# A change to a kernel

A Trainium2 kernel in Tile for eight cores. Each change is traced through the code before it is run; then its result is given, and at the end why.

## The inputs

From the reference program:

~~~python
kernel_name = 'mk_decoder_postln_d1_seqx_r8_d9b96c'
~~~

The reference program's inputs, by name, type and shape, before any split over the cores:

~~~text
x: bfloat16 [1, 1024, 128]
ctx_1024: bfloat16 [1, 6404, 128]
L0_attn_U: bfloat16 [128, 32]
L0_xattn_Wq: bfloat16 [128, 128]
L0_xattn_bq: bfloat16 [128]
L0_xattn_Wk: bfloat16 [128, 128]
L0_xattn_bk: bfloat16 [128]
L0_xattn_Wv: bfloat16 [128, 128]
L0_xattn_bv: bfloat16 [128]
L0_xattn_Wo: bfloat16 [128, 128]
L0_xattn_bo: bfloat16 [128]
L0_ffn_clip_x: bfloat16 [1]
L0_ffn_clip_down: bfloat16 [1]
L0_ffn_w_gate: bfloat16 [352, 128]
L0_ffn_w_up: bfloat16 [352, 128]
L0_ffn_w_down: bfloat16 [128, 352]
~~~

## The kernel

This version passes the check below.

~~~python
import math
import concourse.tile as tile
import concourse.bass as bass
from concourse import mybir
from concourse.masks import make_identity
F32 = mybir.dt.float32
BF = mybir.dt.bfloat16
HF = mybir.dt.float16
I32 = mybir.dt.int32
I8 = mybir.dt.int8
ACT = mybir.ActivationFunctionType
ALU = mybir.AluOpType
AX = mybir.AxisListType
T = 1024
D = 128
S = 6404
H = 16
NT = 50
NL = S - NT * 128
FI = 352
EPS = 1e-5
MAGIC = 12582912.0
QMAX = 127.0
LOGIT_SAFE = 60.0
def input_shard_spec():
    return {}
def kernel(tc, ins, outs):
    nc = tc.nc
    x, ctx, U = ins["x"], ins["ctx_1024"], ins["L0_attn_U"]
    out = outs[0]
    groups = [list(range(8))]
    PE, VE, SC, PO, SP = nc.tensor, nc.vector, nc.scalar, nc.gpsimd, nc.sync
    ET = mybir.EngineType
    with tc.sbuf_pool(name="const", bufs=1) as cp, tc.sbuf_pool(name="work", bufs=1) as wp, \
            tc.sbuf_pool(name="roll", bufs=4) as rp, tc.psum_pool(name="psacc", bufs=1) as pa, \
            tc.manual_schedule(engines={ET.PE, ET.Activation, ET.DVE, ET.SP}):
        def st(shape, dt, name, pool=wp, **kw):
            return pool.tile(shape, dt, name=name, **kw)
        xall = st([128, 8, D], BF, "xall")
        x_v = x[0, :, :].rearrange("(p n) d -> p n d", p=128)
        SP.dma_start(out=xall[:, 0:4, :], in_=x_v[:, 0:4, :])
        u_sb = st([D, 32], BF, "u_sb")
        SC.dma_start(out=u_sb[:], in_=U[:, :])
        SP.dma_start(out=xall[:, 4:8, :], in_=x_v[:, 4:8, :])
        wts = {}
        for nm in ("Wk", "Wq", "Wv", "Wo"):
            wts[nm] = st([D, D], BF, nm)
        cols = st([D, 3], BF, "cols")
        ctx_sb = st([128, NT, D], BF, "ctx_sb")
        ctx_v = ctx[0, 0:NT * 128, :].rearrange("(p n) d -> p n d", p=128)
        chunks = [(c * 4, min(4, NT - c * 4)) for c in range((NT + 3) // 4)]
        bo_row = st([1, D], BF, "bo_row")
        clips = st([1, 2], BF, "clips")
        ctx_l = st([32, D], BF, "ctx_l")
        wg_sb = st([128, 3, D], BF, "wg_sb")
        wu_sb = st([128, 3, D], BF, "wu_sb")
        wd_sb = st([D, FI], BF, "wd_sb")
        def load_w(nm):
            SP.dma_start(out=wts[nm][:], in_=ins["L0_xattn_" + nm][:, :])
        def load_col(i, nm):
            SP.dma_start(out=cols[:, i:i + 1], in_=ins["L0_xattn_" + nm][:].unsqueeze(1))
        def load_ctx(a, b):
            SP.dma_start(out=ctx_sb[:, a:b, :], in_=ctx_v[:, a:b, :])
        load_ctx(0, 4)
        load_w("Wk")
        load_w("Wq")
        load_col(0, "bq")
        load_col(1, "bk")
        load_w("Wv")
        load_ctx(4, 12)
        load_ctx(12, 31)
        load_ctx(31, 50)
        load_w("Wo")
        load_col(2, "bv")
        SP.dma_start(out=ctx_l[0:NL, :], in_=ctx[0, NT * 128:S, :])
        SP.dma_start(out=ctx_l[NL:32, :], in_=ctx[0, S - 32:S - NL, :])
        SP.dma_start(out=bo_row[:], in_=ins["L0_xattn_bo"][:].unsqueeze(0))
        SP.dma_start(out=clips[:, 0:1], in_=ins["L0_ffn_clip_x"][:].unsqueeze(0))
        SP.dma_start(out=clips[:, 1:2], in_=ins["L0_ffn_clip_down"][:].unsqueeze(0))
        for w_sb, nm in ((wg_sb, "w_gate"), (wu_sb, "w_up")):
            w = ins["L0_ffn_" + nm]
            SP.dma_start(out=w_sb[:, 0:2, :], in_=w[0:256, :].rearrange("(c p) d -> p c d", p=128))
            SP.dma_start(out=w_sb[0:96, 2, :], in_=w[256:352, :])
        SP.dma_start(out=wd_sb[:], in_=ins["L0_ffn_w_down"][:, :])
        zrow = st([1, 512], BF, "zrow", cp)
        VE.memset(zrow[:], 0.0)
        SC.preload_act_table_set("natural_log_exp_and_others")
        pid_pe = PE.partition_id()
        eps = st([128, 1], F32, "eps", cp)
        VE.memset(eps[:], EPS)
        identb = st([128, 128], BF, "identb", cp)
        make_identity(nc, identb[:])
        ja = st([96, T], BF, "ja")
        VE.memset(ja[:], -1.0)
        xaug = st([128, 8, D + 1], BF, "xaug")
        PO.memset(xaug[:, :, D:D + 1], 1.0)
        pidx = st([128, 4], I32, "pidx", cp)
        PO.iota(pidx[:], pattern=[[0, 4]], base=0, channel_multiplier=1)
        hidx = st([128, 4], I32, "hidx", cp)
        PO.iota(hidx[:], pattern=[[8, 4]], base=0, channel_multiplier=0)
        VE.tensor_scalar(pidx[:], pidx[:], 24, None, op0=ALU.bitwise_and)
        hmask = st([128, 4], F32, "hmask", cp)
        VE.tensor_tensor(hmask[:], pidx[:], hidx[:], op=ALU.is_equal)
        VE.tensor_scalar(hmask[:], hmask[:], 1.0 / math.sqrt(8.0), None, op0=ALU.mult)
        bidx = st([128, H], I32, "bidx", cp)
        PO.iota(bidx[:], pattern=[[-8, H]], base=0, channel_multiplier=1)
        ident = st([128, 128], F32, "ident", cp)
        ones_row = st([1, 128], F32, "ones_row", cp)
        VE.memset(ones_row[:], 1.0)
        for w_sb in (wg_sb, wu_sb):
            PO.memset(w_sb[96:128, 2, :], 1.0)
        pid_ve = VE.partition_id()
        kT = st([128, NT * 128], HF, "kT")
        vt = st([128, NT, H, 32], HF, "vt")
        u3 = st([D, 3, 32], BF, "u3")
        SC.copy(u3[:], u_sb[:].unsqueeze(1).to_broadcast([D, 3, 32]))
        PO.tensor_copy(xaug[:, :, 0:D], xall[:])
        cmat = st([128, 128], BF, "cmat", cp)
        PO.tensor_scalar(cmat[:], identb[:], -1.0 / D, None, op0=ALU.add)
        bcol = st([128, 2], F32, "bcol", cp)
        PO.tensor_copy(bcol[:, 0:2], cols[:, 0:2])
        bqm = st([128, 4], F32, "bqm", cp)
        PO.tensor_scalar(bqm[:], hmask[:], bcol[:, 0:1], None, op0=ALU.mult)
        vt_odd = vt[:].rearrange("p n (a b h) s -> p n a b h s", a=2, b=2)[:, :, :, 1, :, :]
        def vt_const(a, b):
            PO.memset(vt[:, a:b, :, 24:25], 1.0)
            for i in range(2):
                PO.memset(vt_odd[:, a:b, i, :, 0:16], 0.0)
        vt_const(0, 4)
        PO.tensor_copy(ident[:], identb[:])
        for a, b in ((4, 12), (12, 24), (24, 36), (36, NT)):
            vt_const(a, b)
        def weights(v, g):
            return v[..., 16:25] if g % 2 == 0 else v[..., 0:25]
        def acc_rows(h, g):
            return acc[32 * h:32 * h + (9 if g % 2 == 0 else 25), g // 2, :]
        quads = [slice(32 * j, 32 * j + 32) for j in range(4)]
        def prep_chunk(c, tile3):
            t0, n = chunks[c]
            tp = tile3(0, [128, 4, 128], BF, "tp")
            for i in range(n):
                for q in quads:
                    PE.transpose(tp[q, i, :], ctx_sb[:, t0 + i, q], identb[:])
            cT = st([128, 4, 128], BF, "cT", rp)
            VE.tensor_copy(cT[:, 0:n, :], tp[:, 0:n, :])
            key_max(c - 1, kT[:, t0 * 128 - 512:t0 * 128])
            yield 1
            kp = tile3(1, [128, 4, 128], F32, "kp")
            for q in quads:
                PE.matmul(kp[q, 0:n, :], wts["Wk"][:, q], cT[:, 0:n, :], start=True, stop=True)
            VE.tensor_scalar(kT[:, t0 * 128:(t0 + n) * 128], kp[:, 0:n, :], bcol[:, 1:2], None, op0=ALU.add)
            yield 1
            vp = tile3(2, [128, 4, 128], F32, "vp")
            for i in range(n):
                for q in quads:
                    PE.matmul(vp[q, i, :], cT[:, i, q], wts["Wv"][:], start=True, stop=True)
            VE.tensor_copy(vt[:, t0:t0 + n, :, 16:24], vp[:, 0:n, :].rearrange("p n (h d) -> p n h d", d=8))
            yield 1
        kmx = st([128, len(chunks) + 1], F32, "kmx")
        def key_max(c, keys):
            VE.tensor_reduce(kmx[:, c:c + 1], keys, axis=AX.XY if len(keys.shape) == 3 else AX.X, op=ALU.max,
                             apply_absolute_value=True)
        kl = st([128, 4, 32], HF, "kl")
        vl = st([128, H, 32], HF, "vl")
        def norm_stats(src, name, eps=eps):
            stats = st([128, 6], F32, name + "_st")
            VE.bn_stats(stats[:], src)
            mv = st([128, 2], F32, name + "_mv")
            VE.bn_aggr(mv[:], stats[:])
            rstd = st([128, 2], F32, name + "_rs")
            SC.activation(rstd[:, 0:1], mv[:, 1:2], ACT.Ln, bias=eps[:])
            SC.activation(rstd[:, 1:2], rstd[:, 0:1], ACT.Exp, scale=-0.5)
            return mv, rstd
        def layernorm(dst, src, name, eps=eps):
            mv, rstd = norm_stats(src, name, eps)
            cent = st([128, D], F32, name + "_c")
            VE.tensor_scalar(cent[:], src, mv[:, 0:1], None, op0=ALU.subtract)
            VE.tensor_scalar(dst, cent[:], rstd[:, 1:2], None, op0=ALU.mult)
            return cent, rstd
        acc = pa.tile([128, 3, 128], F32, name="acc")
        PE.matmul(acc[:], zrow[:, 0:128], zrow[:, 0:384], start=True, stop=False, skip_group_check=True)
        o2 = acc[:, 2, :]
        x1 = st([128, D], F32, "x1")
        qb = st([128, 4, 128], HF, "qb")
        with tc.psum_pool(name="ps0", bufs=1) as p0:
            def bank(i, shape, dt, name):
                return p0.tile(shape, dt, name=name, tag="b%d" % i)
            xT = st([128, 8, 128], BF, "xT")
            yc = st([128, 8, 32], BF, "yc")
            ysq = st([128, 8, 32], F32, "ysq")
            nn = st([128, 8], F32, "nn")
            p1 = st([128, 8, 128], BF, "p1")
            tps = [bank(i, [128, 4, 128], BF, "xtp%d" % i) for i in range(2)]
            for n in range(4):
                PE.transpose(tps[0][:, n, :], xall[:, n, :], identb[:])
            VE.tensor_copy(xT[:, 0:4, :], tps[0][:])
            otp = bank(2, [128, 128], BF, "otp")
            PE.transpose(otp[:], xall[:, bass.ds(pid_pe, 1), :].rearrange("p a d -> p (a d)"), identb[:])
            for n in range(4):
                PE.transpose(tps[1][:, n, :], xall[:, 4 + n, :], identb[:])
            xoT = st([128, 128], BF, "xoT")
            SC.copy(xoT[:], otp[:])
            SC.copy(xT[:, 4:8, :], tps[1][:])
            yip = bank(5, [96, 128], F32, "yip")
            ycps = [bank(3 + j, [128, 4, 32], F32, "ycp%d" % j) for j in range(2)]
            yps = [bank(6 - 4 * j, [32, 512], F32, "yp%d" % j) for j in range(2)]
            def y_cols(j):
                for n in range(4):
                    PE.matmul(ycps[j][:, n, :], xT[:, 4 * j + n, :], u_sb[:], start=True, stop=True)
                SC.copy(yc[:, 4 * j:4 * j + 4, :], ycps[j][:])
            def y_norm(j):
                VE.tensor_tensor(ysq[:, 4 * j:4 * j + 4, :], yc[:, 4 * j:4 * j + 4, :], yc[:, 4 * j:4 * j + 4, :], op=ALU.mult)
                VE.tensor_reduce(nn[:, 4 * j:4 * j + 4], ysq[:, 4 * j:4 * j + 4, :], axis=AX.X, op=ALU.add, negate=True)
            yi = st([96, 128], BF, "yi")
            ib = st([96, 128], BF, "ib")
            isq = st([96, 128], F32, "isq")
            PE.matmul(yip[:], u3[:], xoT[:], start=True, stop=True)
            VE.tensor_copy(yi[:], yip[:])
            VE.tensor_tensor(isq[:], yi[:], yi[:], op=ALU.mult)
            VE.tensor_copy(ib[:], isq[:])
            VE.tensor_scalar(ib[0:32, :], yi[0:32, :], 2.0, None, op0=ALU.mult)
            VE.tensor_tensor(ib[64:96, :], isq[64:96, :], ib[64:96, :], op=ALU.subtract)
            y_cols(0)
            PE.matmul(yps[0][:], u_sb[:], xT[:, 0:4, :], start=True, stop=True)
            SC.copy(ja[0:32, 0:512], yps[0][:])
            y_norm(0)
            y_cols(1)
            PE.matmul(yps[1][:], u_sb[:], xT[:, 4:8, :], start=True, stop=True)
            SC.copy(ja[0:32, 512:1024], yps[1][:])
            y_norm(1)
            dps = [bank(j, [128, 4, 128], F32, "dp%d" % j) for j in range(2)]
            ap = bank(2, [128, D + 1], F32, "ap")
            wqp = bank(3, [128, 128], F32, "wqp")
            PE.matmul(wqp[:], cmat[:], wts["Wq"][:], start=True, stop=True)
            ctp = bank(5, [128, 4, 128], BF, "ctp")
            apT = bank(3, [128, 128], F32, "apT")
            for n in range(8):
                if n == 4:
                    for i in range(4):
                        PE.transpose(ctp[:, i, :], ctx_sb[:, i, :], identb[:])
                PE.matmul(dps[n // 4][:, n % 4, :], ja[:, n * 128:n * 128 + 128], ib[:], start=True, stop=True)
            wq32 = st([128, 128], F32, "wq32")
            VE.tensor_copy(wq32[:], wqp[:])
            wq16 = st([128, 128], HF, "wq16")
            VE.tensor_copy(wq16[:], wq32[:])
            xqp = bank(4, [128, 128], F32, "xqp")
            PE.matmul(xqp[:], xoT[:], wq16[:], start=True, stop=True)
            cT0 = st([128, 4, 128], BF, "cT", rp)
            VE.tensor_copy(cT0[:], ctp[:])
            xq_own = st([128, 128], F32, "xq_own")
            VE.tensor_copy(xq_own[:], xqp[:])
            for n in range(8):
                SC.activation(p1[:, n, :], dps[n // 4][:, n % 4, :], ACT.Exp, bias=nn[:, n:n + 1])
                PE.matmul(ap[:], p1[:, n, :], xaug[:, n, :], start=(n == 0), stop=(n == 7))
                PE.matmul(apT[:], xaug[:, n, 0:D], p1[:, n, :], start=(n == 0), stop=(n == 7))
            ckp = bank(6, [128, 512], F32, "ckp")
            PE.matmul(ckp[:], wts["Wk"][:], cT0[:], start=True, stop=True)
            apTs = st([128, 128], F32, "apTs")
            SC.copy(apTs[:], apT[:])
            qrp = bank(1, [128, 128], F32, "qrp")
            PE.matmul(qrp[:], apTs[:], wq32[:], start=True, stop=True)
            cvp = bank(4, [128, 4, 128], F32, "cvp")
            for i in range(4):
                PE.matmul(cvp[:, i, :], cT0[:, i, :], wts["Wv"][:], start=True, stop=True)
            den = ap[:, D:D + 1]
            h1 = st([128, D], F32, "h1")
            VE.scalar_tensor_tensor(h1[:], xall[:, bass.ds(pid_ve, 1), :].rearrange("p a d -> p (a d)"), den, ap[:, 0:D],
                                    op0=ALU.mult, op1=ALU.add)
            r1 = st([128, 2], F32, "r1")
            VE.reciprocal(r1[:, 0:1], den)
            st1 = st([128, 6], F32, "st1")
            VE.bn_stats(st1[:], h1[:])
            VE.tensor_tensor(r1[:, 1:2], r1[:, 0:1], r1[:, 0:1], op=ALU.mult)
            mv1 = st([128, 2], F32, "mv1")
            VE.bn_aggr(mv1[:], st1[:])
            rs1 = st([128, 3], F32, "rs1")
            SC.activation(rs1[:, 0:1], mv1[:, 1:2], ACT.Ln, bias=eps[:], scale=r1[:, 1:2])
            SC.activation(rs1[:, 1:2], rs1[:, 0:1], ACT.Exp, scale=-0.5)
            SC.activation(kT[:, 0:512], ckp[:], ACT.Identity, bias=bcol[:, 1:2])
            qrow = st([128, 128], HF, "qrow")
            VE.scalar_tensor_tensor(qrow[:], qrp[:], r1[:, 0:1], xq_own[:], op0=ALU.mult, op1=ALU.add)
            dg = st([128, 128], HF, "dg")
            VE.tensor_scalar(dg[:], identb[:], rs1[:, 1:2], None, op0=ALU.mult)
            qps = [bank(3 + 2 * i, [128, 128], F32, "qp%d" % i) for i in range(2)]
            for i in range(2):
                PE.matmul(qps[i][:], qrow[:], dg[:], start=True, stop=True)
            VE.scalar_tensor_tensor(qb[:, 0:2, :], qps[0][:].unsqueeze(1).to_broadcast([128, 2, 128]), bcol[:, 0:1],
                                    hmask[:, 0:2].unsqueeze(2).to_broadcast([128, 2, 128]), op0=ALU.add, op1=ALU.mult)
            for h in (2, 3):
                SC.activation(qb[:, h, :], qps[1][:], ACT.Identity, scale=hmask[:, h:h + 1], bias=bqm[:, h:h + 1])
            VE.tensor_copy(vt[:, 0:4, :, 16:24], cvp[:].rearrange("p n (h d) -> p n h d", d=8))
            VE.tensor_tensor(rs1[:, 2:3], rs1[:, 1:2], r1[:, 0:1], op=ALU.mult)
            VE.tensor_scalar(x1[:], h1[:], mv1[:, 0:1], rs1[:, 2:3], op0=ALU.subtract, op1=ALU.mult)
        pp = None
        def ps_p(shape, dt, name):
            return pp.tile(shape, dt, name=name, tag="prep", bufs=1)
        def prep_any(i, shape, dt, name):
            return ps_p(shape, dt, name)
        def prep_left():
            VE.memset(kl[:], 0.0)
            VE.memset(vl[:], 0.0)
            tp = ps_p([128, 32], BF, "tpl")
            PE.transpose(tp[:], ctx_l[:], identb[0:32, 0:32])
            cT = st([128, 32], BF, "cTl")
            VE.tensor_copy(cT[:], tp[:])
            yield 1
            kp = ps_p([128, 32], F32, "kpl")
            PE.matmul(kp[:], wts["Wk"][:], cT[:], start=True, stop=True)
            for g in range(4):
                r = slice(32 * g, 32 * g + 32)
                VE.tensor_scalar(kl[r, g, :], kp[r, :], bcol[r, 1:2], None, op0=ALU.add)
            yield 1
            vp = ps_p([128, 128], F32, "vpl")
            for g in range(4):
                PE.matmul(vp[32 * g:32 * g + 32, :], cT[:], wts["Wv"][:], start=True, stop=True)
            for g in range(4):
                r = slice(32 * g, 32 * g + NL)
                VE.tensor_copy(vl[r, 4 * g:4 * g + 4, 16:24],
                               vp[r, 32 * g:32 * g + 32].rearrange("p (h d) -> p h d", d=8))
                VE.memset(vl[r, 4 * g:4 * g + 4, 24:25], 1.0)
            key_max(len(chunks), kl[:])
            yield 1
        wqT = {}
        wsc = {}
        def prep_ffn_in(nm, w_sb):
            amax = st([128, 3], F32, "amax_" + nm)
            VE.tensor_reduce(amax[:], w_sb[:], axis=AX.X, op=ALU.max, apply_absolute_value=True)
            sc = st([128, 3], F32, "sc_" + nm)
            VE.tensor_scalar(sc[:], amax[:], 1.0 / QMAX, None, op0=ALU.mult)
            inv = st([128, 3], F32, "inv_" + nm)
            VE.reciprocal(inv[:], sc[:])
            wsc[nm] = sc
            yield 1
            qi = st([128, 3, D], F32, "qi_" + nm)
            qib = st([128, 3, D], BF, "qib_" + nm)
            for c in range(3):
                VE.tensor_scalar(qi[:, c, :], w_sb[:, c, :], inv[:, c:c + 1], MAGIC, op0=ALU.mult, op1=ALU.add)
            VE.tensor_scalar(qib[:], qi[:], MAGIC, None, op0=ALU.subtract)
            VE.memset(qib[96:128, 2, :], 0.0)
            yield 1
            yield 1
            wp_ = ps_p([128, 3, 128], BF, "wp_" + nm)
            for c in range(3):
                for q in quads:
                    PE.transpose(wp_[q, c, :], qib[:, c, q], identb[:])
            wqT[nm] = st([128, 3, 128], BF, "wqT_" + nm)
            VE.tensor_copy(wqT[nm][:], wp_[:])
            yield 1
        wdT = st([128, 2, 3, 128], BF, "wdT")
        def prep_ffn_out():
            amd = st([128, 1], F32, "amd")
            VE.tensor_reduce(amd[:], wd_sb[:], axis=AX.X, op=ALU.max, apply_absolute_value=True)
            scd = st([128, 1], F32, "scd")
            VE.tensor_scalar(scd[:], amd[:], 1.0 / QMAX, None, op0=ALU.mult)
            invd = st([128, 1], F32, "invd")
            VE.reciprocal(invd[:], scd[:])
            qd = st([128, FI], F32, "qd")
            wds = st([128, 384], F32, "wds")
            wdh = st([128, 2, 384], BF, "wdh")
            VE.tensor_scalar(qd[:], wd_sb[:], invd[:], MAGIC, op0=ALU.mult, op1=ALU.add)
            yield 1
            VE.memset(wds[:, FI:], 0.0)
            VE.tensor_scalar(wds[:, 0:FI], qd[:], MAGIC, scd[:], op0=ALU.subtract, op1=ALU.mult)
            VE.tensor_copy(wdh[:, 0, :], wds[:])
            yield 1
            VE.tensor_tensor(wdh[:, 1, :], wds[:], wdh[:, 0, :], op=ALU.subtract)
            yield 1
            for i in range(2):
                wdp = ps_p([128, 3, 128], BF, "wdp%d" % i)
                for c in range(3):
                    for j, q in enumerate(quads):
                        PE.transpose(wdp[q, c, :], wdh[:, i, c * 128 + 32 * j:c * 128 + 32 * j + 32], identb[:])
                VE.tensor_copy(wdT[:, i, :, :], wdp[:])
                yield 1
        sgl = st([1, 2, 128], F32, "sgl")
        x1b = st([128, D], F32, "x1b")
        def prep_rows():
            sg = st([1, 2], F32, "sg")
            SC.activation(sg[:], clips[:], ACT.Exp, scale=-1.0)
            yield 1
            VE.tensor_scalar(sg[:], sg[:], 1.0, QMAX, op0=ALU.add, op1=ALU.mult)
            VE.reciprocal(sg[:], sg[:])
            for i in range(2):
                VE.tensor_scalar(sgl[:, i, :], ones_row[:], sg[:, i:i + 1], None, op0=ALU.mult)
            bvw = st([128, 128], BF, "bvw")
            VE.tensor_copy(bvw[:], cols[:, 2:3].to_broadcast([128, 128]))
            ones_rowb = st([1, 128], BF, "ones_rowb")
            VE.memset(ones_rowb[:], 1.0)
            yield 1
            yield 1
            bp = ps_p([128, 128], F32, "bvo")
            PE.matmul(bp[:], bvw[:], wts["Wo"][:], start=True, stop=False)
            PE.matmul(bp[:], ones_rowb[:], bo_row[:], start=False, stop=True)
            VE.tensor_tensor(x1b[:], bp[:], x1[:], op=ALU.add)
            yield 1
            wc = st([128, D], F32, "wc")
            both = ((x1b, x1b[:]), (wc, wts["Wo"][:]))
            m = st([128, 2], F32, "m")
            for i, (_, src) in enumerate(both):
                VE.tensor_reduce(m[:, i:i + 1], src, axis=AX.X, op=ALU.add)
            VE.tensor_scalar(m[:], m[:], 1.0 / D, None, op0=ALU.mult)
            for i, (dst, src) in enumerate(both):
                VE.tensor_scalar(dst[:], src, m[:, i:i + 1], None, op0=ALU.subtract)
            yield 1
            VE.tensor_copy(wo2[:, 0, :], wc[:])
            VE.tensor_tensor(wo2[:, 1, :], wc[:], wo2[:, 0, :], op=ALU.subtract)
            yield 1
            add_x1b()
            yield 1
        def add_x1b():
            PE.matmul(o2, ident[:], x1b[:], start=False, stop=False, skip_group_check=True)
        wo2 = st([128, 2, D], BF, "wo2")
        def steps():
            for c in range(1, len(chunks)):
                yield from prep_chunk(c, prep_any)
            yield from prep_bound()
        flag = st([1, 1], I32, "flag")
        def prep_bound():
            blk = st([128, H], F32, "blk")
            VE.tensor_scalar(bidx[:], bidx[:], -8, None, op0=ALU.bitwise_and)
            VE.tensor_scalar(blk[:], bidx[:], 0, None, op0=ALU.is_equal)
            qabs = st([128, 128], F32, "qabs")
            VE.tensor_reduce(qabs[:], qb[:].rearrange("p h q -> p q h"), axis=AX.X, op=ALU.max, apply_absolute_value=True)
            kmax = st([128, 1], F32, "kmax")
            key_max(len(chunks) - 1, kT[:, 512 * (len(chunks) - 1):])
            VE.tensor_reduce(kmax[:], kmx[:], axis=AX.X, op=ALU.max)
            VE.tensor_scalar(blk[:], blk[:], kmax[:], None, op0=ALU.mult)
            yield 1
            bnp = ps_p([H, 128], F32, "bnp")
            PE.matmul(bnp[:], blk[:], qabs[:], start=True, stop=True)
            bnd = st([H, 1], F32, "bnd")
            VE.tensor_reduce(bnd[:], bnp[:], axis=AX.X, op=ALU.max)
            yield 1
            bnt = ps_p([1, H], F32, "bnt")
            PE.transpose(bnt[:], bnd[:], ident[0:H, 0:H])
            bn1 = st([1, 1], F32, "bn1")
            VE.tensor_reduce(bn1[:], bnt[:], axis=AX.X, op=ALU.max)
            VE.tensor_scalar(flag[:], bn1[:], LOGIT_SAFE, None, op0=ALU.is_gt)
            yield 1
        def steps2():
            yield from prep_left()
            yield from prep_ffn_in("g", wg_sb)
            yield from prep_ffn_in("u", wu_sb)
            yield from prep_ffn_out()
            yield from prep_rows()
        accs = st([128, 2, 128], F32, "accs")
        with tc.psum_pool(name="ps1", bufs=1, reuse_waits="tile") as p1_:
            pp = p1_
            def ps_s(shape, dt, name):
                return pp.tile(shape, dt, name=name, tag="s", bufs=2)
            spt = [ps_s([128, 3, 512], F32, "sp"), ps_s([128, 3, 512], F32, "sp")]
            units = [(t, g) for t in range(NT) for g in range(4)]
            left_at = 29
            units.insert(3 * left_at, None)
            batches = [units[i:i + 3] for i in range(0, len(units), 3)]
            batches[-1:] = [batches[-1][:2], batches[-1][2:]]
            def attend_first(bt):
                pt = st([128, 3, 4, 128], BF, "pt", rp)
                for j in range(2):
                    for i, (t, g) in enumerate(bt):
                        r = slice(32 * g, 32 * g + 32)
                        PE.matmul(spt[j][:, i, 0:256], kT[r, t * 128:t * 128 + 128], qb[r, 2 * j:2 * j + 2, :], start=True, stop=True)
                    SC.activation(pt[:, :, 2 * j:2 * j + 2, :], spt[j][:, :, 0:256].rearrange("p u (h q) -> p u h q", h=2), ACT.Exp)
                return pt
            def attend(bt):
                pt = st([128, 3, 4, 128], BF, "pt", rp)
                sp_ = ps_s([128, 3, 512], F32, "sp")
                for i, u in enumerate(bt):
                    if u is None:
                        for g in range(4):
                            PE.matmul(sp_[32 * g:32 * g + 32, i, :], kl[:, g, :], qb[:], start=True, stop=True)
                    else:
                        t, g = u
                        r = slice(32 * g, 32 * g + 32)
                        PE.matmul(sp_[:, i, :], kT[r, t * 128:t * 128 + 128], qb[r, :, :], start=True, stop=True)
                n = len(bt)
                SC.activation(pt[:, 0:n, :, :], sp_[:, 0:n, :], ACT.Exp)
                return pt
            def gather(bt, pt):
                for i, u in enumerate(bt):
                    if u is None:
                        todo_ = [(g, weights(vl[:, 4 * g:4 * g + 4, :], g)) for g in range(4)]
                    else:
                        todo_ = [(u[1], weights(vt[:, u[0], 4 * u[1]:4 * u[1] + 4, :], u[1]))]
                    for g, v in todo_:
                        for h in range(4):
                            PE.matmul(acc_rows(h, g), v[:, h, :], pt[:, i, h, :],
                                      start=False, stop=False, skip_group_check=True)
            def attend_shifted(late):
                def scores(keys, w, dst):
                    sa, sb = ps_s([128, 3, 512], F32, "sqa"), ps_s([128, 3, 512], F32, "sqb")
                    for g in range(4):
                        r = slice(32 * g, 32 * g + 32)
                        for h in range(4):
                            o = sa[:, g, h * w:h * w + w] if g < 3 else sb[:, 0, h * w:h * w + w]
                            PE.matmul(o, qb[r, h, :], keys(r, g), start=True, stop=True)
                    for g in range(4):
                        o = sa[:, g, 0:4 * w] if g < 3 else sb[:, 0, 0:4 * w]
                        VE.tensor_reduce(dst[:, 4 * g:4 * g + 4], o.rearrange("p (h k) -> p h k", h=4), axis=AX.X, op=ALU.max)
                mx = st([128, H], F32, "mx")
                mt = st([128, H], F32, "mt")
                scores(lambda r, g: kl[r, g, :], 32, mx)
                kst = st([128, 128], HF, "kst")
                vst = st([128, H, 32], HF, "vst")
                VE.memset(vst[:], 0.0)
                with tc.For_i(0, NT, 1) as t:
                    VE.tensor_copy(kst[:], kT[:, bass.ds(t * 128, 128)])
                    scores(lambda r, g: kst[r, :], 128, mt)
                    VE.tensor_tensor(mx[:], mx[:], mt[:], op=ALU.max)
                mpad = st([128, 4, 32], F32, "mpad")
                VE.memset(mpad[:], 0.0)
                VE.tensor_scalar(mpad[:, :, 0:4], mx[:].rearrange("p (g k) -> p g k", k=4), -1.0, None, op0=ALU.mult)
                mtp = ps_p([128, 128], F32, "mtp")
                PE.transpose(mtp[:], mpad[:].rearrange("p g j -> p (g j)"), ident[:])
                mT = st([128, 128], BF, "mT")
                VE.tensor_copy(mT[:], mtp[:])
                kmask = st([128, 4], F32, "kmask")
                VE.tensor_reduce(kmask[:], ident[:].rearrange("p (g j) -> p j g", j=32)[:, 0:4, :], axis=AX.X, op=ALU.add)
                rows = st([128, 4, 128], BF, "rows")
                VE.tensor_tensor(rows[:], mT[:].unsqueeze(1).to_broadcast([128, 4, 128]),
                                 kmask[:].unsqueeze(2).to_broadcast([128, 4, 128]), op=ALU.mult)
                ones = st([128, 128], BF, "ones")
                VE.memset(ones[:], 1.0)
                lone = st([128, 4, 32], BF, "lone")
                VE.memset(lone[:], 0.0)
                for g in range(4):
                    VE.memset(lone[32 * g:32 * g + 32, g, :], 1.0)
                PE.matmul(acc[:], zrow[:, 0:128], zrow[:, 0:384], start=True, stop=False, skip_group_check=True)
                add_x1b()
                pf = st([128, 3, 4, 128], BF, "pf")
                def collect(units_, pv, v):
                    for i, g in units_:
                        for h in range(4):
                            PE.matmul(acc_rows(h, g), weights(v[:, 4 * g + h, :], g), pv[:, i, h, :],
                                      start=False, stop=False, skip_group_check=True)
                sl_ = ps_s([128, 3, 512], F32, "sfl")
                for g in range(4):
                    PE.matmul(sl_[32 * g:32 * g + 32, 0, :], kl[:, g, :], qb[:], start=True, stop=False)
                    PE.matmul(sl_[32 * g:32 * g + 32, 0, :], lone[:, g, :], rows[:], start=False, stop=True)
                SC.activation(pf[:, 0, :, :], sl_[:, 0, :], ACT.Exp)
                collect([(0, g) for g in range(4)], pf, vl)
                with tc.For_i(0, NT, 1) as t:
                    VE.tensor_copy(kst[:], kT[:, bass.ds(t * 128, 128)])
                    VE.tensor_copy(vst[:, :, 16:25], vt[:, bass.ds(t, 1), :, 16:25].rearrange("p a h d -> p (a h) d"))
                    for gs in ((0, 1, 2), (3,)):
                        sf = ps_s([128, 3, 512], F32, "sf")
                        for i, g in enumerate(gs):
                            r = slice(32 * g, 32 * g + 32)
                            PE.matmul(sf[:, i, :], kst[r, :], qb[r, :, :], start=True, stop=False)
                            PE.matmul(sf[:, i, :], ones[r, :], rows[r, :, :], start=False, stop=True)
                        SC.activation(pf[:, 0:len(gs), :, :], sf[:, 0:len(gs), :], ACT.Exp)
                        collect(list(enumerate(gs)), pf, vst)
                VE.memset(qb[:], 0.0)
                VE.memset(vt[:], 0.0)
                for pt in late:
                    VE.memset(pt[:], 0.0)
            pend = []
            main, todo = steps(), steps2()
            left = 1
            unsafe = None
            for b, bt in enumerate(batches):
                pend.append((bt, attend(bt) if b else attend_first(bt)))
                if b >= 2:
                    gather(*pend.pop(0))
                if b in (0, left_at, left_at + 2):
                    continue
                if b % 3 != 2 and left is not None:
                    left = next(main, None)
                    if left is None:
                        unsafe = nc.values_load(flag[0:1, 0:1], min_val=0, max_val=1)
                else:
                    next(todo, None)
            for _ in todo:
                pass
            assert left is None
            with tc.If(unsafe > 0):
                attend_shifted([p[1] for p in pend])
            for p in pend:
                gather(*p)
            for g in range(2):
                VE.tensor_copy(accs[:, g, :], acc[:, g, :])
        with tc.psum_pool(name="ps2", bufs=1, reuse_waits="tile") as p2:
            def bk(i, shape, dt, name):
                return p2.tile(shape, dt, name=name, tag="t%d" % i)
            warm = bk(2, [128, 512], F32, "warm")
            def keep_warm(n, w=256):
                for _ in range(n):
                    PE.matmul(warm[:, 0:w], kT[:, 0:128], kT[:, 0:w], start=True, stop=True)
            op_ = [bk((0, 6)[g], [128, 4, 2, 16], F32, "op%d" % g) for g in range(2)]
            for g in range(2):
                PE.transpose(op_[g][:], accs[:, g, :], ident[:])
            keep_warm(3)
            rden = st([128, 2, 4, 2], F32, "rden")
            on = st([128, 2, 2, 4, 8], F32, "on")
            for g in range(2):
                VE.reciprocal(rden[:, g, :, :], op_[g][:, :, :, 8])
            for g in range(2):
                VE.tensor_tensor(on[:, g, :, :, :].rearrange("p b h d -> p h b d"), op_[g][:, :, :, 0:8],
                                 rden[:, g, :, :].unsqueeze(3).to_broadcast([128, 4, 2, 8]), op=ALU.mult)
            oTp = bk(1, [128, 128], F32, "oTp")
            PE.transpose(oTp[:], on[:].rearrange("p g b h d -> p (g b h d)"), ident[:])
            keep_warm(2)
            keep_warm(1, 128)
            oT = st([128, 2, 128], BF, "oT")
            VE.tensor_copy(oT[:, 0, :], oTp[:])
            VE.tensor_tensor(oT[:, 1, :], oTp[:], oT[:, 0, :], op=ALU.subtract)
            for i, j in ((0, 0), (0, 1), (1, 0)):
                PE.matmul(o2, oT[:, i, :], wo2[:, j, :], start=False, stop=False, skip_group_check=True)
            keep_warm(7)
            mv2, rs2 = norm_stats(o2, "ln2")
            lmc = st([128, 1], F32, "lmc")
            VE.tensor_reduce(lmc[:], o2, axis=AX.X, op=ALU.max, apply_absolute_value=True)
            lm0 = st([128, 1], F32, "lm0")
            VE.tensor_tensor(lm0[:], lmc[:], rs2[:, 1:2], op=ALU.mult)
            x2 = st([128, D], F32, "x2")
            VE.tensor_scalar(x2[:], o2, rs2[:, 1:2], None, op0=ALU.mult)
            SC.preload_act_table_set("silu_and_others")
            m_all = [st([1, 8], F32, "m_all%d" % i) for i in range(2)]
            y_all = [st([64, 8, D], BF, "y_all%d" % i) for i in range(2)]
            with tc.collective(replica_groups=groups, sems=4,
                               shared_outs=[m_all[0][:], m_all[1][:], y_all[0][:], y_all[1][:]]) as cc:
                def chip_max(lm, i, b0, meanwhile=None):
                    lp = bk(b0, [1, 128], F32, "lp%d" % i)
                    PE.transpose(lp[:], lm, ident[:])
                    if meanwhile is not None:
                        meanwhile()
                    keep_warm(7)
                    l1 = st([1, 1], F32, "l1%d" % i)
                    VE.tensor_reduce(l1[:], lp[:], axis=AX.X, op=ALU.max)
                    inc = cc.remote_dma_broadcast_einops(m_all[i][:], l1[:], remote_sem=cc.sems[i], repeat="R p c -> S p (R c)")
                    cc.wait_inc(cc.sems[i], inc, acquire=[m_all[i][:]])
                    bp = bk(b0 + 0, [128, 8], F32, "bp%d" % i)
                    PE.matmul(bp[:], sgl[:, i, :], m_all[i][:], start=True, stop=True)
                    keep_warm(5)
                    gm = st([128, 2], F32, "gm%d" % i)
                    VE.tensor_reduce(gm[:, 0:1], bp[:], axis=AX.X, op=ALU.max)
                    VE.reciprocal(gm[:, 1:2], gm[:, 0:1])
                    return gm[:, 0:1], gm[:, 1:2]
                x2T = st([128, 128], F32, "x2T")
                def turn():
                    x2p = bk(5, [128, 128], F32, "x2p")
                    PE.transpose(x2p[:], x2[:], ident[:])
                    SC.copy(x2T[:], x2p[:])
                s_x, i_x = chip_max(lm0[:], 0, 3, turn)
                xq8 = st([128, 128], I8, "xq8")
                VE.tensor_scalar(xq8[:], x2T[:], i_x, None, op0=ALU.mult)
                xq = st([128, 128], BF, "xq")
                VE.tensor_copy(xq[:], xq8[:])
                cg = st([128, 3], F32, "cg")
                VE.tensor_scalar(cg[:], wsc["g"][:], s_x, None, op0=ALU.mult)
                cu = st([128, 3], F32, "cu")
                VE.tensor_scalar(cu[:], wsc["u"][:], s_x, None, op0=ALU.mult)
                gps, ups = [], []
                for c in range(3):
                    gp = bk((0, 1, 4)[c], [128, 128], F32, "gp%d" % c)
                    PE.matmul(gp[:], wqT["g"][:, c, :], xq[:], start=True, stop=True)
                    gps.append(gp)
                    up = bk((5, 6, 3)[c], [128, 128], F32, "up%d" % c)
                    PE.matmul(up[:], wqT["u"][:, c, :], xq[:], start=True, stop=True)
                    ups.append(up)
                keep_warm(10)
                sl = st([128, 3, 128], F32, "sl")
                hh = st([128, 3, 128], F32, "hh")
                for c in range(3):
                    SC.activation(sl[:, c, :], gps[c][:], ACT.Silu, scale=cg[:, c:c + 1])
                    VE.scalar_tensor_tensor(hh[:, c, :], sl[:, c, :], cu[:, c:c + 1], ups[c][:], op0=ALU.mult, op1=ALU.mult)
                SC.preload_act_table_set("natural_log_exp_and_others")
                lm1 = st([128, 1], F32, "lm1")
                VE.tensor_reduce(lm1[:], hh[:], axis=AX.XY, op=ALU.max, apply_absolute_value=True)
                s_h, i_h = chip_max(lm1[:], 1, 3)
                x2i = st([128, D], F32, "x2i")
                PO.tensor_tensor(x2i[:], x2[:], i_h.to_broadcast([128, D]), op=ALU.mult)
                h8 = st([128, 3, 128], I8, "h8")
                hq = st([128, 3, 128], BF, "hq")
                dnp = bk(0, [128, 128], F32, "dnp")
                SC.activation(h8[:, 2, :], hh[:, 2, :], ACT.Copy, scale=i_h)
                SC.copy(hq[:, 2, :], h8[:, 2, :])
                for c in range(2):
                    VE.tensor_scalar(h8[:, c, :], hh[:, c, :], i_h, None, op0=ALU.mult)
                for c in range(2):
                    VE.tensor_copy(hq[:, c, :], h8[:, c, :])
                e3 = st([128, 1], F32, "e3")
                VE.tensor_scalar(e3[:], i_h, i_h, EPS, op0=ALU.mult, op1=ALU.mult)
                PE.matmul(dnp[:], ident[:], x2i[:], start=True, stop=False)
                for c in (0, 2, 1):
                    for i in range(2):
                        PE.matmul(dnp[:], hq[:, c, :], wdT[:, i, c, :], start=False, stop=(c == 1 and i == 1))
                yo = st([128, D], BF, "yo")
                layernorm(yo[:], dnp[:], "ln3", e3)
                halves = [slice(0, 64), slice(64, 128)]
                incs = [cc.remote_dma_broadcast_einops(y_all[i][:], yo[q, :], remote_sem=cc.sems[2 + i], repeat="R p f -> S p R f")
                        for i, q in enumerate(halves)]
                for i, q in enumerate(halves):
                    cc.wait_inc(cc.sems[2 + i], incs[i], acquire=[y_all[i][:]])
            out_v = out[0, :, :].rearrange("(p r) f -> p r f", r=8)
            SP.dma_start(out=out_v[halves[0]], in_=y_all[0][:])
            SC.dma_start(out=out_v[halves[1]], in_=y_all[1][:])
~~~

## The check

Each version is built for the chip and then run in the instruction-level simulator with its race detector on. The run must end, and the outputs must be finite and agree with the reference within bounds. A version can fail by a data race, a semaphore race, a deadlock, NaN or inf, wrong values, a read of memory that it has not written, or a refusal by the build. The simulator fills memory that was never written with NaN and refuses most reads of bytes that still belong to an earlier tile. Tile gives a tile its slot at its first write; tiles of one tag take their slots in the order in which the code first writes them, while other ready work may be reordered; a deadlock over slots is found when the kernel is built.

## Change 1, to the kernel above

~~~diff
--- before.py
+++ after.py
@@ -162,21 +162,14 @@
                              apply_absolute_value=True)
         kl = st([128, 4, 32], HF, "kl")
         vl = st([128, H, 32], HF, "vl")
-        def norm_stats(src, name, eps=eps):
-            stats = st([128, 6], F32, name + "_st")
-            VE.bn_stats(stats[:], src)
-            mv = st([128, 2], F32, name + "_mv")
-            VE.bn_aggr(mv[:], stats[:])
+        def rms(src, name, eps):
+            sq = st([128, D], F32, name + "_sq")
+            var = st([128, 1], F32, name + "_var")
+            VE.scalar_tensor_tensor(sq[:], src, 1.0, src, op0=ALU.mult, op1=ALU.mult, accum_out=var[:])
             rstd = st([128, 2], F32, name + "_rs")
-            SC.activation(rstd[:, 0:1], mv[:, 1:2], ACT.Ln, bias=eps[:])
+            SC.activation(rstd[:, 0:1], var[:], ACT.Ln, bias=eps[:], scale=1.0 / D)
             SC.activation(rstd[:, 1:2], rstd[:, 0:1], ACT.Exp, scale=-0.5)
-            return mv, rstd
-        def layernorm(dst, src, name, eps=eps):
-            mv, rstd = norm_stats(src, name, eps)
-            cent = st([128, D], F32, name + "_c")
-            VE.tensor_scalar(cent[:], src, mv[:, 0:1], None, op0=ALU.subtract)
-            VE.tensor_scalar(dst, cent[:], rstd[:, 1:2], None, op0=ALU.mult)
-            return cent, rstd
+            return rstd
         acc = pa.tile([128, 3, 128], F32, name="acc")
         PE.matmul(acc[:], zrow[:, 0:128], zrow[:, 0:384], start=True, stop=False, skip_group_check=True)
         o2 = acc[:, 2, :]
@@ -231,11 +224,11 @@
             dps = [bank(j, [128, 4, 128], F32, "dp%d" % j) for j in range(2)]
             ap = bank(2, [128, D + 1], F32, "ap")
             wqp = bank(3, [128, 128], F32, "wqp")
-            PE.matmul(wqp[:], cmat[:], wts["Wq"][:], start=True, stop=True)
             ctp = bank(5, [128, 4, 128], BF, "ctp")
             apT = bank(3, [128, 128], F32, "apT")
             for n in range(8):
                 if n == 4:
+                    PE.matmul(wqp[:], cmat[:], wts["Wq"][:], start=True, stop=True)
                     for i in range(4):
                         PE.transpose(ctp[:, i, :], ctx_sb[:, i, :], identb[:])
                 PE.matmul(dps[n // 4][:, n % 4, :], ja[:, n * 128:n * 128 + 128], ib[:], start=True, stop=True)
@@ -244,15 +237,18 @@
             wq16 = st([128, 128], HF, "wq16")
             VE.tensor_copy(wq16[:], wq32[:])
             xqp = bank(4, [128, 128], F32, "xqp")
-            PE.matmul(xqp[:], xoT[:], wq16[:], start=True, stop=True)
             cT0 = st([128, 4, 128], BF, "cT", rp)
             VE.tensor_copy(cT0[:], ctp[:])
             xq_own = st([128, 128], F32, "xq_own")
-            VE.tensor_copy(xq_own[:], xqp[:])
             for n in range(8):
                 SC.activation(p1[:, n, :], dps[n // 4][:, n % 4, :], ACT.Exp, bias=nn[:, n:n + 1])
                 PE.matmul(ap[:], p1[:, n, :], xaug[:, n, :], start=(n == 0), stop=(n == 7))
-                PE.matmul(apT[:], xaug[:, n, 0:D], p1[:, n, :], start=(n == 0), stop=(n == 7))
+                if n == 2:
+                    PE.matmul(xqp[:], xoT[:], wq16[:], start=True, stop=True)
+                    VE.tensor_copy(xq_own[:], xqp[:])
+                for m in ((n - 3,) if n < 7 else (4, 5, 6, 7)):
+                    if m >= 0:
+                        PE.matmul(apT[:], xaug[:, m, 0:D], p1[:, m, :], start=(m == 0), stop=(m == 7))
             ckp = bank(6, [128, 512], F32, "ckp")
             PE.matmul(ckp[:], wts["Wk"][:], cT0[:], start=True, stop=True)
             apTs = st([128, 128], F32, "apTs")
@@ -365,13 +361,16 @@
             yield 1
             VE.tensor_tensor(wdh[:, 1, :], wds[:], wdh[:, 0, :], op=ALU.subtract)
             yield 1
+            wdp = ps_p([128, 3, 128], F32, "wdp")
             for i in range(2):
-                wdp = ps_p([128, 3, 128], BF, "wdp%d" % i)
                 for c in range(3):
                     for j, q in enumerate(quads):
-                        PE.transpose(wdp[q, c, :], wdh[:, i, c * 128 + 32 * j:c * 128 + 32 * j + 32], identb[:])
-                VE.tensor_copy(wdT[:, i, :, :], wdp[:])
-                yield 1
+                        PE.matmul(wdp[q, c, :], wdh[:, i, c * 128 + 32 * j:c * 128 + 32 * j + 32], cmat[:],
+                                  start=(i == 0), stop=(i == 1))
+            VE.tensor_copy(wdT[:, 0, :, :], wdp[:])
+            VE.tensor_tensor(wdT[:, 1, :, :], wdp[:], wdT[:, 0, :, :], op=ALU.subtract)
+            yield 1
+            yield 1
         sgl = st([1, 2, 128], F32, "sgl")
         x1b = st([128, D], F32, "x1b")
         def prep_rows():
@@ -607,7 +606,7 @@
             for i, j in ((0, 0), (0, 1), (1, 0)):
                 PE.matmul(o2, oT[:, i, :], wo2[:, j, :], start=False, stop=False, skip_group_check=True)
             keep_warm(7)
-            mv2, rs2 = norm_stats(o2, "ln2")
+            rs2 = rms(o2, "ln2", eps)
             lmc = st([128, 1], F32, "lmc")
             VE.tensor_reduce(lmc[:], o2, axis=AX.X, op=ALU.max, apply_absolute_value=True)
             lm0 = st([128, 1], F32, "lm0")
@@ -686,7 +685,8 @@
                     for i in range(2):
                         PE.matmul(dnp[:], hq[:, c, :], wdT[:, i, c, :], start=False, stop=(c == 1 and i == 1))
                 yo = st([128, D], BF, "yo")
-                layernorm(yo[:], dnp[:], "ln3", e3)
+                rs3 = rms(dnp[:], "ln3", e3)
+                VE.tensor_scalar(yo[:], dnp[:], rs3[:, 1:2], None, op0=ALU.mult)
                 halves = [slice(0, 64), slice(64, 128)]
                 incs = [cc.remote_dma_broadcast_einops(y_all[i][:], yo[q, :], remote_sem=cc.sems[2 + i], repeat="R p f -> S p R f")
                         for i, q in enumerate(halves)]
~~~

### Trace

1. The hunks in order.
 - Hunk 1 replaces `norm_stats`/`layernorm` with `rms`, which uses one `scalar_tensor_tensor` with `accum_out=var[:]`, then Ln with `scale=1.0 / D`, then Exp. It adds SBUF tiles `_sq` and `_var`.
 - Hunk 2 moves the `wqp` matmul (tag b3) into the `n == 4` branch.
 - Hunk 3 moves the `xqp` matmul and `xq_own` copy (tag b4) to n == 2, and delays the `apT` matmuls (tag b3) by three trips.
 - Hunk 4 turns the `wdp` transposes into matmuls with `cmat` that accumulate over i in one F32 tile of tag "prep".
 - Hunk 5 calls `rms(o2, "ln2", eps)`.
 - Hunk 6 calls `rms(dnp[:], "ln3", e3)` and scales `dnp` into `yo`.

2. Hunk 2, tag b3. First writes in code order are `ycp0`, `wqp` (n == 4), `apT` (next loop), then `qp0`. `wqp` needs `ycp0` to have been read by `SC.copy(yc...)`, which is issued earlier. Its reader `VE.tensor_copy(wq32[:], wqp[:])` still follows the loop, and Tile orders it after the matmul. `wts["Wq"]` and `cmat` are written well before. On b5, `ctp` follows `yip` as it did. Nothing here changes a value.

3. Hunk 3, tag b4. The order is `ycp1`, `xqp`, `cvp`. `xqp` is written at n == 2 from `wq16`, which VE produces before the loop; `cvp` comes after the loop. Could PE and VE wait on each other? VE's queue runs wq32, wq16, cT0, xq_own. Only xq_own waits on the n == 2 matmul, and that matmul waits only on wq16. There is no cycle.

4. The `apT` loop by trips: n = 0, 1, 2 give m = -3, -2, -1, all skipped. n = 3 gives m = 0 with start; n = 4, 5, 6 give 1, 2, 3; n = 7 gives 4, 5, 6, 7, stopping at 7. All eight terms appear once, and each `p1[:, m, :]` was written by the Exp of an earlier or the same trip. `ap` is in b2 and `apT` in b3, so the interleaved groups are in separate banks. The new Python name `m` is assigned in `kernel`; `prep_rows` has its own local `m`. The loop is sound.

5. Hunk 4, legality and shape. `wdh[:, i, ...]` is [128, 32] BF, `cmat` is [128, 128] BF, and the output `wdp[q, c, :]` is 32 partitions by 128 F32. The tile is 3 × 128 × 4 = 1536 bytes, within one bank; "prep" already held 2048-byte `kp` tiles. PSUM totals acc 1, prep 1, s 2 × 3, which is 8 banks. `cmat` holds -1/128 and 127/128, both exact in bf16. Algebraically, chunk-transposed times `cmat` centres each row over D, as intended.

6. Hunk 4, written bits. Are several accumulation groups open in one bank and quadrant? The loop is i outer, c middle, j inner, with `start=(i == 0), stop=(i == 1)`. Take quadrant 0.
 - i = 0, c = 0: start clears the bank's bits in quadrant 0, writes columns 0–127 and sets their bits.
 - i = 0, c = 1: start clears the whole 2 KiB bank for that quadrant, the bits of columns 0–127 included, then sets 128–255.
 - i = 0, c = 2: start clears again, and only columns 256–383 remain set.
 - i = 1, c = 0: no start; the bits are clear, so the result overwrites the high part instead of adding. c = 1 goes the same way.
 - i = 1, c = 2: the bits are set, so it adds.
 The Trainium skill's PSUM page states exactly this: a second `first_mm` in an open bank and quadrant makes the first group's next matmul overwrite its partial sum, without an error from the chip.

7. The size of that damage. `wdh[:, 1, :]` is `wds` minus its bf16 rounding, at most roughly 1/256 of the weight. For c = 0 and c = 1, `wdT[:, 0]` is a copy of only this residual, and `wdT[:, 1]` is its rounding remainder. So 256 of the 352 FFN features nearly vanish from `dnp` in `PE.matmul(dnp[:], hq[:, c, :], wdT[:, i, c, :], ...)`. The values stay finite. These matmuls also lack `skip_group_check=True`, which the `acc` matmuls carry; whether a group check refuses this pattern is not printed.

8. Hunks 5 and 6, the operands of `rms`. `VE.scalar_tensor_tensor(sq[:], src, 1.0, src, ...)` takes `src` as both tensor inputs. In the first call `src` is `o2 = acc[:, 2, :]`, in the second `dnp[:]`; both are PSUM. The PSUM page of the Trainium skill says that a VectorE instruction may take at most one tensor input from PSUM, and that the second is read as zeros without a report. Elsewhere each VE instruction has one PSUM tensor; `h1` adds only a pointer scalar.

9. The consequence. With the second input zero, `sq` is 0 and `var` is 0, so rstd becomes eps^-0.5, about 316, for both norms. For ln3 the result is `dnp` scaled by e3^-0.5 rather than normalised: finite and far off. If a simulator reads both inputs plainly, the sum of squares is right and this site does no harm. A refusal of the operand pair is also conceivable, but no printed line shows it.

10. The means. `o2` is built from centred `x1b` and centred `wo2`, so dropping its mean is algebraically sound. `dnp` adds centred `x2i` to the down projection, which the intended `wdT` would centre. `scale=1.0 / D` turns the sum into a variance, and `eps`/`e3` stay as biases. `mv2` and `cent` have no remaining reader. The removed blocks carry no explicit wait.

11. Weighing. The loop moves are safe. The interleaved starts in `wdp` lose the main part of two thirds of the down weights on every schedule, and the double PSUM operand independently spoils both norms. No NaN follows: the bits and data are defined, and eps keeps Ln finite. Building checks for either pattern remain the main alternative. The forecast is finite but wrong outputs, first caused by the `wdp` groups.

Verdict before the run: it gives wrong values (chance of passing: 4 in 100).

### Result

The version was refused by the build.

~~~text
AssertionError: scalar_tensor_tensor: in0 and in1 cannot both be in PSUM; an instruction reads at most one non-scalar input from PSUM (copy one to SBUF first)
~~~

## Trying a fix

Step 8 found it: both `rms` calls pass PSUM, `o2` and `dnp[:]`, as `in0` and `in1`. One repair is an SBUF operand, supplied once inside `rms`. Step 6 names the hidden `wdp` fault; completing each group before the next `start` cures it.

~~~diff
--- before.py
+++ after.py
@@ -166,5 +166,7 @@
             sq = st([128, D], F32, name + "_sq")
             var = st([128, 1], F32, name + "_var")
-            VE.scalar_tensor_tensor(sq[:], src, 1.0, src, op0=ALU.mult, op1=ALU.mult, accum_out=var[:])
+            cent = st([128, D], F32, name + "_c")
+            VE.tensor_copy(cent[:], src)
+            VE.scalar_tensor_tensor(sq[:], cent[:], 1.0, src, op0=ALU.mult, op1=ALU.mult, accum_out=var[:])
             rstd = st([128, 2], F32, name + "_rs")
             SC.activation(rstd[:, 0:1], var[:], ACT.Ln, bias=eps[:], scale=1.0 / D)
@@ -363,7 +365,7 @@
             yield 1
             wdp = ps_p([128, 3, 128], F32, "wdp")
-            for i in range(2):
-                for c in range(3):
-                    for j, q in enumerate(quads):
+            for c in range(3):
+                for j, q in enumerate(quads):
+                    for i in range(2):
                         PE.matmul(wdp[q, c, :], wdh[:, i, c * 128 + 32 * j:c * 128 + 32 * j + 32], cmat[:],
                                   start=(i == 0), stop=(i == 1))
~~~

Each `rms` now has one SBUF and one PSUM tensor, so the assertion is satisfied. Two F32 tiles add 1024 bytes per partition, a small amount. Each `wdp` group adds its high and low parts before another start clears the bits, so the down weights are complete. The remaining risk is that `accum_out` does not sum, or that the folded centring leaves a mean outside the bounds; both seem unlikely. Chance of passing: 85 in 100.

The patched version passed the check.

The run confirms that both hunks together satisfy the build and bring the outputs within bounds; the patched version was not run on a chip. The first hunk cures the operand fault. It gives up a little of the single-pass square: `VE.tensor_copy(cent[:], src)` adds one VectorE instruction and one tile per call. The loop order was not tested alone, so its need rests on the bit rule.

## Why change 1 failed

The deciding rule stands in the message: an instruction reads at most one non-scalar input from PSUM. The PSUM page of the Trainium skill gives the same limit for VectorE. Before the change, `VE.bn_stats(stats[:], src)` took a single tensor input, so a PSUM `src` was legal there.

The interleaved `wdp` groups are a separate fault, and no run showed their effect. The removed transposes added nothing together, so cleared bits cost them nothing.

On a chip. The build refuses this version, so no program exists and nothing reaches a chip.

The trace in hindsight. Step 8 found the deciding line: "both are PSUM". Step 9 then followed the operands into execution, "rstd becomes eps^-0.5, about 316", and set the build aside with "no printed line shows it". Step 11 kept that order and ranked the `wdp` groups first. A refusal by the build comes before any value is computed, and the check lists it as a failure of its own, so an operand pair over the limit that step 8 had just stated had to rank ahead of wrong numbers.

The printed code pointed the same way: the other VectorE instructions with two tensor inputs have at most one in PSUM, for instance `qrow`, which pairs `qrp` with the SBUF copy `xq_own`.

Step 3 is also incomplete. Besides `wq16`, the `xqp` matmul waits for `xoT` and for the b4 slot, which `SC.copy(yc[:, 4 * j:4 * j + 4, :], ycps[j][:])` frees; its conclusion of no cycle still stands. The bit count in step 6 is right.

Two numbers are loose as well. Step 9 gives 316 "for both norms", but the ln3 call passes `e3` as its bias, so with a zero sum its factor would be e3^-0.5, as the next sentence of that step says. Step 11 speaks of two thirds of the down weights, while the two chunks hold 256 of the 352 features, which is about 73 per cent.

To carry over. When a VectorE instruction with two tensor inputs is put into a helper, check the memory of the argument at every call site; if both inputs are PSUM, rank a refusal by the build ahead of any fault that appears only in computed values.
